# A change to a kernel

A Trainium2 kernel in raw Bass. Each change is traced through the code before it is run; then its result is given, and at the end why.

## The inputs

From the reference program:

~~~python
kernel_name = 'mk_lm_tower_d1_tok_ids1024_r4_c6f0f7'
~~~

The reference program's inputs, by name, type and shape:

~~~text
x: int32 [16, 128]
mask_BS_i2_0: int32 [16, 128]
L0_tok_W_word: float32 [30522, 256]
L0_tok_W_pos: float32 [128, 256]
L0_tok_W_seg: float32 [3, 256]
L0_tok_gamma: float32 [256]
L0_tok_beta: float32 [256]
L0_attn_Wq: float32 [256, 256]
L0_attn_Wkv: float32 [128, 256]
L0_attn_Wproj: float32 [256, 256]
L0_ffn_W_gate: float32 [256, 8]
L0_ffn_b_gate: float32 [8]
L0_ffn_W1: float32 [8, 256, 256]
L0_ffn_b1: float32 [8, 256]
L0_ffn_W2: float32 [8, 256, 256]
L0_ffn_b2: float32 [8, 256]
~~~

## The kernel

This version passes the check below. Parts that the changes do not touch are left out, as marked.

~~~python
from contextlib import ExitStack
import numpy as np
import concourse.bass as bass
from concourse import mybir
ALU = mybir.AluOpType
ACT = mybir.ActivationFunctionType
F32 = mybir.dt.float32
F32R = mybir.dt.float32r
BF16 = mybir.dt.bfloat16
I32 = mybir.dt.int32
U32 = mybir.dt.uint32
AX_X = mybir.AxisListType.X
P = 128
SEQS = 16
PAIRS = SEQS // 2
D = 256
KC = D // P
HEADS, KVH, HD = 16, 4, 16
REP = HEADS // KVH
QK = (HEADS + KVH) * HD
QKV = QK + KVH * HD
EXPERTS, TOPK = 8, 2
TOKENS = SEQS * P
CAP = TOKENS + P
SLOTS = TOKENS * TOPK // P + EXPERTS - 1
SPARE = EXPERTS - 1
ROW = D + 2
NO_TOKEN = float(1 << 20)
LN_EPS, NORM_EPS, TOK_EPS = 1e-5, 1e-6, 1e-6
MASKED = -30000.0
PADV = 160
LN_STEPS, NORM_STEPS, ROPE_STEPS, STAGE_STEPS = 14, 6, 3, 4
ROUTE_STEPS, CHOSEN_STEPS, TABLE_STEPS = 9, 2, 12
XBUF, YBUF, CBUF, RBUF = 4, 4, 8, 2
C_ID, C_COS, C_SIN = 0, 128, 144
C_ECAP, C_EID = 160, 168
C_SLOT = 176
C_THR = C_SLOT + SLOTS
C_TRI = C_THR + SEQS
C_TOK = C_TRI + EXPERTS * EXPERTS
C_HALF = C_TOK + SEQS
C_WIDTH = C_HALF + 2
B_ID, B_BEFORE, B_ONES, B_MASK = 0, 128, 256, 384
B_WIDTH = 384 + REP * P
LOADED = 13
class SlotValues:
    def __init__(self, nc, table, engine, max_val):
        self.nc, self.table, self.engine, self.max_val, self.values = nc, table, engine, max_val, {}
    def __call__(self, s):
        if s not in self.values:
            a, b = s, min(s + LOADED, SLOTS)
            _, values = self.nc.values_load_multi_w_load_instructions(
                self.table[0:1, a:b], engines=[self.engine], min_val=0, max_val=self.max_val,
                skip_runtime_bounds_check_because="the table is worked out within the bounds")
            self.values = dict(zip(range(a, b), values)) | {k: v for k, v in self.values.items() if k > a - 3}
        return self.values[s]
def attention_moe_program(nc, x_idx, seg_idx, w_word, w_pos, w_seg, gamma, beta, w_qkv, w_proj,
                          w_gate, b_gate, w1, b1, w2, b2, consts, consts_bf, out):
    x_rows = nc.dram_tensor("x_rows", (EXPERTS * CAP + SPARE * P, ROW), F32).ap()
    y_rows = nc.dram_tensor("y_rows", (TOPK * TOKENS, D), F32).ap()
    with ExitStack() as ctx:
        def sb(name, shape, dt=F32):
            return ctx.enter_context(nc.sbuf_tensor(name, shape, dt))
        def sem(name):
            return ctx.enter_context(nc.semaphore(name))
        cf = sb("cf", [P, C_WIDTH])
        cb = sb("cb", [P, B_WIDTH], BF16)
        ident = cf[:, C_ID:C_ID + P]
        gam = sb("gam", [P, D])
        bet = sb("bet", [P, D])
        bg = sb("bg", [P, EXPERTS])
# ... lines 72 to 80 left out
        wg = sb("wg", [P, KC, EXPERTS])
# ... lines 82 to 85 left out
        half = sb("half", [P, 2])
# ... lines 87 to 103 left out
        vz = sb("vz", [P, 2, 2, KVH * PADV])
        kpad = sb("kpad", [P, 2, KVH, P], F32R)
# ... lines 106 to 124 left out
        pad_rows = sb("pad_rows", [P, ROW])
# ... lines 126 to 129 left out
        cnt = sb("cnt", [P, EXPERTS])
        over = sb("over", [P, EXPERTS, SEQS])
        tiles = sb("tiles", [P, EXPERTS])
        before_e = sb("before_e", [P, EXPERTS, EXPERTS])
# ... lines 134 to 142 left out
        ps = ctx.enter_context(nc.psum_tensor("ps", [P, 8, 512], F32))
        s_const = sem("s_const")
        s_idx = sem("s_idx")
        s_pos = [sem(f"s_pos{n}") for n in range(5)]
        s_word = [sem(f"s_word{t}") for t in range(SEQS)]
        s_emb = [sem(f"s_emb{t}") for t in range(SEQS)]
        s_wraw = sem("s_wraw")
        s_w1raw, s_w2raw = sem("s_w1raw"), sem("s_w2raw")
        s_hi, s_split_hi, s_split = sem("s_hi"), sem("s_split_hi"), sem("s_split")
        s_half, s_seen0, s_nred, s_root = sem("s_half"), sem("s_seen0"), sem("s_nred"), sem("s_root")
        s_qhi = sem("s_qhi")
        s_place, s_picked, s_rstd3 = sem("s_place"), sem("s_picked"), sem("s_rstd3")
        s_init = sem("s_init")
        s_ln = sem("s_ln")
        s_rstd = sem("s_rstd")
        s_xn = sem("s_xn")
        s_xTp, s_xThi, s_xTlo = sem("s_xTp"), sem("s_xThi"), sem("s_xTlo")
        s_qkv = sem("s_qkv")
        s_sq, s_rope, s_norm, s_v = sem("s_sq"), sem("s_rope"), sem("s_norm"), sem("s_v")
# ... lines 162 to 175 left out
        s_pads = sem("s_pads")
# ... lines 177 to 186 left out
        s_mix, s_out = sem("s_mix"), sem("s_out")
        def bc(ap, n, axis):
            ap = ap.unsqueeze(axis)
            shape = list(ap.shape)
            shape[axis] = n
            return ap.broadcast_to(shape)
        def part(t, *shape):
            flat = t.rearrange("p a c -> p (a c)") if len(t.shape) == 3 else t.rearrange("p b a c -> p (b a c)")
            return flat[:, 0:shape[0] * shape[1]].rearrange("p (m n) -> p m n", m=shape[0])
# ... lines 196 to 200 left out
        POS = [(0, 2), (2, 4), (4, 8), (8, 12), (12, SEQS)]
        def bank(n, cols=512):
            return ps[:, n, 0:cols]
        S_BANK, Q_BANK, X_BANK, V_BANK, QKV_BANK = 0, 2, 4, 5, 6
        qk_ps = ps[:, QKV_BANK:QKV_BANK + 2, 0:QK]
        v_ps = ps[:, QKV_BANK:QKV_BANK + 2, QK:QKV].rearrange("p a (g d) -> p a g d", d=HD)
        y_ps = ps[:, Q_BANK:Q_BANK + 2, :].rearrange("p a (s c) -> p a s c", c=2 * HD)
        vz_v = vz.rearrange("p b a (g c) -> p b a g c", c=PADV)
        qk_n = qsin.rearrange("p a n -> p (a n)")
        q_n = qk_n[:, 0:2 * HEADS * HD].rearrange("p (s d) -> p s d", d=HD)
        k_n = qk_n[:, 2 * HEADS * HD:].rearrange("p (s d) -> p s d", d=HD)
        def q_stage(b):
            v = qst[:, b].rearrange("p a s (c l d) -> p (a s) c l d", c=2, l=2)
            return v[:, :, :, 0], v[:, :, :, 1]
        raw_f = raw.rearrange("p k e d -> p (k e d)")
        w1_f = [w1_hi.rearrange("p k n -> p (k n)"), w1_lo.rearrange("p k n -> p (k n)")]
        w2_f = [w2_hi.rearrange("p k n -> p (k n)"), w2_lo.rearrange("p k n -> p (k n)")]
        PIECES = 4
        W2_AT = (1, 2, 3, 4)
        PIECE = KC * EXPERTS * D // PIECES
        ITERATIONS = range(-2, PAIRS + 2)
        def live(p):
            return 0 <= p < PAIRS
        def write_padding(eng, first, end):
            eng.wait_ge(s_padrow, 1)
            for e in range(first, end):
                at = eng.value_load(pad_row[0:1, e:e + 1], min_val=e * CAP, max_val=e * CAP + TOKENS)
                eng.dma_start(x_rows[bass.ds(at, P), :], pad_rows[:]).then_inc(s_pads, 16)
        block = ctx.enter_context(nc.Block())
        @block.sync
        def _(sp):
            sp.dma_start(widx[:], x_idx).then_inc(s_idx, 16)
            sp.dma_start(sidx[:], seg_idx).then_inc(s_idx, 16)
            for n, (a, b) in enumerate(POS):
                if n == 1:
                    sp.dma_start(gam[:], gamma.partition_broadcast(P)).then_inc(s_const, 16)
                    sp.dma_start(bet[:], beta.partition_broadcast(P)).then_inc(s_const, 16)
                    sp.dma_start(cf[:], consts).then_inc(s_const, 16)
                    sp.dma_start(cb[:], consts_bf).then_inc(s_const, 16)
                    sp.dma_start(bg[:], b_gate.partition_broadcast(P)).then_inc(s_const, 16)
                    sp.dma_start(wg[:], w_gate.rearrange("(k p) e -> p k e", p=P)).then_inc(s_const, 16)
                    sp.wait_ge(s_emb[1], 16)
                sp.dma_start(h[:, a:b, :], bc(w_pos, b - a, 1)).then_inc(s_pos[n], 16)
            sp.wait_ge(s_hi, 4)
            for k in range(KC):
                sp.dma_start(raw[:, k], w1.rearrange("e (k p) d -> k p e d", p=P)[k]).then_inc(s_w1raw, 16)
            sp.wait_ge(s_split, 8)
            for k in range(KC):
                sp.dma_start(raw[:, k], w2.rearrange("e (k p) d -> k p e d", p=P)[k]).then_inc(s_w2raw, 16)
            sp.wait_ge(s_pv, 2 * PAIRS)
            sp.dma_start(b1_f, b1.rearrange("e d -> (e d)").partition_broadcast(P)).then_inc(s_bias, 16)
            sp.dma_start(b2_f, b2.rearrange("e d -> (e d)").partition_broadcast(P)).then_inc(s_bias, 16)
            write_padding(sp, 0, 4)
            sp.wait_ge(s_table, TABLE_STEPS)
            slot_at = SlotValues(nc, slot_row, mybir.EngineType.SP, EXPERTS * CAP + (SPARE - 1) * P)
            def load_slot(s, n):
                sp.dma_start(slot_x[:, n, :], x_rows[bass.ds(slot_at(s), P), :]).then_inc(s_slot[n], 16)
            slot_at(0)
            sp.wait_ge(s_pads, 16 * (EXPERTS + SPARE))
            for n in range(RBUF):
                sp.wait_ge(s_scat[n], 16 * 2 * TOPK * (PAIRS // RBUF))
            for s in range(XBUF):
                load_slot(s, s)
            for s in range(XBUF, SLOTS):
                sp.wait_ge(s_sxp, s - XBUF + 1)
                sp.wait_ge(s_to, s - XBUF + 1)
                load_slot(s, s % XBUF)
            for n in range(YBUF):
                sp.wait_ge(s_sent[n], 16 * len(range(n, SLOTS, YBUF)))
            back = y_rows.rearrange("(k t p) d -> t p k d", k=TOPK, p=P)
            for t in range(SEQS):
                n = t % CBUF
                if t >= CBUF:
                    sp.wait_ge(s_mix, 2 * (t - CBUF + 2 - t % 2))
                sp.dma_start(coming[:, n], back[t]).then_inc(s_back[n], 16)
        @block.gpsimd
        def _(pool):
            def gather(t, table, idx, done):
                nc.gpsimd.indirect_dma_start(
                    out=h[:, t, :], out_offset=None, in_=table,
                    in_offset=bass.IndirectOffsetOnAxis(ap=idx[:, t:t + 1], axis=0),
                    compute_op=ALU.add).then_inc(done, 16)
            def words(t):
                pool.wait_ge(s_pos[max(n for n, (a, b) in enumerate(POS) if a <= t)], 16)
                gather(t, w_word, widx, s_word[t])
            def segments(t):
                pool.wait_ge(s_word[t], 16)
                gather(t, w_seg, sidx, s_emb[t])
            pool.wait_ge(s_idx, 32)
            for t in range(2):
                words(t)
            nc.gpsimd.memset(half[:], -0.5).then_inc(s_half, 1)
            nc.gpsimd.memset(pad_rows[:, 0:D], 0.0).then_inc(s_half, 1)
            nc.gpsimd.memset(pad_rows[:, D:D + 1], NO_TOKEN).then_inc(s_half, 1)
            nc.gpsimd.memset(pad_rows[:, D + 1:ROW], 0.0).then_inc(s_half, 1)
            for t in range(2):
                segments(t)
            nc.gpsimd.memset(kpad[:].bitcast(F32), 0.0).then_inc(s_init, 1)
            nc.gpsimd.memset(vz[:], 0.0).then_inc(s_half, 1)
            pool.wait_ge(s_half, 5)
            nc.gpsimd.memset(vz_v[:, :, :, :, HD:HD + 1], 1.0).then_inc(s_init, 1)
            def power(out_ap, in_ap, done):
                nc.gpsimd.tensor_tensor(out_ap, in_ap, half[:, 0:2], ALU.pow).then_inc(done, 1)
            for i in ITERATIONS:
                if live(i - 2):
                    pool.wait_ge(s_ln3, 5 * (i - 1))
                    power(rstd3[:], var3[:], s_rstd3)
                for t in (2 * (i + 3), 2 * (i + 3) + 1):
                    if t < SEQS:
                        words(t)
                if live(i + 2):
                    p = i + 2
                    pool.wait_ge(s_ln, LN_STEPS * p + 5)
                    power(rstd[:], var_e[:], s_rstd)
                if live(i + 1):
                    pool.wait_ge(s_rope, ROPE_STEPS * (i + 2))
                    nc.gpsimd.tensor_tensor(qcos[:], qcos[:], qsin[:], ALU.add).then_inc(s_add, 1)
                if live(i + 2):
                    pool.wait_ge(s_ln, LN_STEPS * p + 14)
                    power(rstd[:], var_e[:], s_rstd)
                for t in (2 * (i + 3), 2 * (i + 3) + 1):
                    if t < SEQS:
                        segments(t)
                if live(i + 1):
                    p = i + 1
                    q_hi, q_lo = q_stage(p % 2)
                    pool.wait_ge(s_qhi, p + 1)
                    nc.gpsimd.tensor_tensor(q_lo, bc(q_n, 2, 2), q_hi.bitcast(F32), ALU.subtract).then_inc(s_qlo, 1)
                if live(i - 2):
                    p = i - 2
                    pool.wait_ge(s_dest, p + 1)
                    for t in (2 * p, 2 * p + 1):
                        for k in range(TOPK):
                            nc.gpsimd.indirect_dma_start(
                                out=x_rows, out_offset=bass.IndirectOffsetOnAxis(ap=dest[:, t, k:k + 1], axis=0),
                                in_=rows[:, t % (2 * RBUF), :], in_offset=None).then_inc(s_scat[p % RBUF], 16)
            def send(s, n):
                nc.gpsimd.indirect_dma_start(
                    out=y_rows, out_offset=bass.IndirectOffsetOnAxis(ap=to_row[:, n:n + 1], axis=0),
                    in_=slot_y[:, n, :], in_offset=None, bounds_check=TOPK * TOKENS - 1,
                    oob_is_err=False).then_inc(s_sent[n], 16)
            for s in range(SLOTS):
                pool.wait_ge(s_ys, s + 1)
                pool.wait_ge(s_to, s + 1)
                send(s, s % YBUF)
        @block.tensor
        def _(pe):
            def split_product(out_ap, lhs, rhs, start=True, stop=True):
                n = len(lhs)
                for k in range(n):
                    (ah, al), (bh, bl) = lhs[k], rhs[k]
                    nc.tensor.matmul(out_ap, ah, bh, start=start and k == 0, stop=False)
                    nc.tensor.matmul(out_ap, ah, bl, start=False, stop=False)
                    last = nc.tensor.matmul(out_ap, al, bh, start=False, stop=stop and k == n - 1)
                return last
            def transpose_pair(n, src, done):
                for k in range(KC):
                    for a in range(2):
                        c = (2 * k + a) * P
                        last = nc.tensor.transpose(ps[:, n, c:c + P], src(a)[:, k * P:(k + 1) * P], ident)
                last.then_inc(done, 1)
            def q_transposes(p, a):
                for pr in range(2):
                    m = 4 * p + 2 * a + pr
                    if pr == 0:
                        pe.wait_ge(s_qlo, p + 1)
                    if m >= 2:
                        pe.wait_ge(s_qT, m - 1)
                    for j in range(REP):
                        two = qst[:, p % 2, a, 4 * j + 2 * pr:4 * j + 2 * pr + 2, :].rearrange("p s c -> p (s c)")
                        last = nc.tensor.transpose(ps[:, Q_BANK + pr, j * P:(j + 1) * P], two.bitcast(F32), ident)
                    last.then_inc(s_qTp, 1)
            def k_transposes(p):
                pe.wait_ge(s_stage, STAGE_STEPS * (p + 1))
                if p >= 1:
                    pe.wait_ge(s_yd, 2 * p)
                for a in range(2):
                    for pr in range(2):
                        c = (2 * a + pr) * P
                        keys = kst[:, p % 2, a, 2 * pr:2 * pr + 2, :].rearrange("p g c -> p (g c)").bitcast(F32)
                        last = nc.tensor.transpose(ps[:, V_BANK, c:c + P], keys, ident)
                last.then_inc(s_kTp, 1)
            def scores(p, a, groups):
                for g in groups:
                    m = 8 * p + 4 * a + g
                    if g == 0:
                        pe.wait_ge(s_kT, 2 * (p + 1))
                        pe.wait_ge(s_const, 16 * 6)
                    pe.wait_ge(s_qT, 4 * p + 2 * a + g // 2 + 1)
                    if m >= 2:
# ... lines 391 to 395 left out
            def values(p, a, groups):
                if groups[0] == 0 and a == 0:
                    pe.wait_ge(s_kT, 2 * (p + 1))
                    pe.wait_ge(s_v, p + 1)
                    pe.wait_ge(s_init, 2)
                if groups[0] == 0 and a == 1:
                    pe.wait_ge(s_yd, 2 * p + 1)
# ... lines 403 to 408 left out
            def gate(p, n):
                pe.wait_ge(s_x2T, p + 1)
                for a in range(2):
                    for k in range(KC):
                        last = nc.tensor.matmul(ps[:, n, EXPERTS * a:EXPERTS * (a + 1)], x2T[:, k, a, :],
                                                wg[:, k, :], start=(k == 0), stop=(k == KC - 1))
                last.then_inc(s_gate, 1)
            def before(p, n):
                pe.wait_ge(s_chosen, CHOSEN_STEPS * (p + 1))
                o = ps[:, n, 0:2 * EXPERTS]
                nc.tensor.matmul(o, cb[:, B_BEFORE:B_BEFORE + P], chosen.rearrange("p a e -> p (a e)"),
                                 start=True, stop=False)
                nc.tensor.matmul(o, cb[:, B_ONES:B_ONES + P], seen.rearrange("p a e -> p (a e)"),
                                 start=False, stop=True).then_inc(s_before, 1)
            def output_transposes(p):
                for a in range(2):
                    pe.wait_ge(s_yd, 2 * p + a + 1)
                    if a == 0:
                        pe.wait_ge(s_qT, 4 * p + 6 if live(p + 1) else 4 * p + 4)
                    for j in range(REP):
                        last = nc.tensor.transpose(ps[:, Q_BANK + a, j * P:(j + 1) * P],
                                                   yd[:, a, j * P:(j + 1) * P], ident)
                    last.then_inc(s_ydT, 1)
            pe.wait_ge(s_const, 16 * 6)
            def expert_transposes(p, n):
                pe.wait_ge(s_x2, 2 * (p + 1))
                transpose_pair(n, lambda a: rows[:, 2 * (p % RBUF) + a, 0:D], s_x2Tp)
            def normalised_transposes(p):
                pe.wait_ge(s_y, 2 * (p + 1))
                if p == PAIRS - 1:
                    pe.wait_ge(s_res, p)
                elif p >= 1:
                    pe.wait_ge(s_place, p)
                transpose_pair(X_BANK, lambda a: y[:, a, :], s_yTp)
            def projection(p):
                pe.wait_ge(s_yTlo, p + 1)
                pe.wait_ge(s_yThi, p + 1)
                for a in range(2):
                    last = split_product(ps[:, X_BANK, a * D:(a + 1) * D],
                                         [(yT_hi[:, k, a, :], yT_lo[:, k, a, :]) for k in range(KC)],
                                         [(wp_hi[:, k, :], wp_lo[:, k, :]) for k in range(KC)])
                    last.then_inc(s_proj, 1)
# ... lines 451 to 514 left out
            SX, SH, ST, SY = 0, 2, 4, 6
            def slot_transposes(s, b, n):
                pe.wait_ge(s_slot[n], (s // XBUF + 1) * 16)
                if s >= 2:
                    pe.wait_ge(s_sxhi, s - 1)
                    pe.wait_ge(s_sxlo, s - 1)
                for k in range(KC):
                    last = nc.tensor.transpose(ps[:, SX + b, k * P:(k + 1) * P], slot_x[:, n, k * P:(k + 1) * P], ident)
                last.then_inc(s_sxp, 1)
            def up(s, b, col):
                pe.wait_ge(s_sxhi, s + 1)
                pe.wait_ge(s_sxlo, s + 1)
                if s >= 2:
                    pe.wait_ge(s_hid, s - 1)
                split_product(ps[:, SH + b, 0:D], [(xT_hi[:, k, b, :], xT_lo[:, k, b, :]) for k in range(KC)],
                              [(w1_hi[:, k, bass.ds(col, D)], w1_lo[:, k, bass.ds(col, D)]) for k in range(KC)]
                              ).then_inc(s_up, 1)
            def hidden_transposes(s, b):
                pe.wait_ge(s_hid, s + 1)
                if s >= 2:
                    pe.wait_ge(s_hThi, s - 1)
                    pe.wait_ge(s_hTlo, s - 1)
                for k in range(KC):
                    last = nc.tensor.transpose(ps[:, ST + b, k * P:(k + 1) * P], hid[:, b, k * P:(k + 1) * P], ident)
                last.then_inc(s_hTp, 1)
            def down(s, b, col):
                pe.wait_ge(s_hThi, s + 1)
                pe.wait_ge(s_hTlo, s + 1)
                if s >= 2:
                    pe.wait_ge(s_ys, s - 1)
                split_product(ps[:, SY + b, 0:D], [(yT_hi[:, k, b, :], yT_lo[:, k, b, :]) for k in range(KC)],
                              [(w2_hi[:, k, bass.ds(col, D)], w2_lo[:, k, bass.ds(col, D)]) for k in range(KC)]
                              ).then_inc(s_down, 1)
# ... lines 548 to 552 left out
                    slot_transposes(s + 2, s % 2, (s + 2) % XBUF)
                if 0 <= s + 1 < SLOTS:
                    up(s + 1, (s + 1) % 2, column(s + 1))
                if 0 <= s < SLOTS:
                    hidden_transposes(s, s % 2)
                if s >= 1:
                    down(s - 1, (s - 1) % 2, column(s - 1))
        @block.scalar
        def _(act):
            act.dma_start(raw_f[:, 0:KC * QKV].rearrange("p (k n) -> p k n", k=KC),
                          w_qkv.rearrange("(k p) n -> p k n", p=P)).then_inc(s_wraw, 16)
            act.dma_start(raw_f[:, KC * QKV:KC * (QKV + D)].rearrange("p (k n) -> p k n", k=KC),
                          w_proj.rearrange("(k p) n -> p k n", p=P)).then_inc(s_wraw, 16)
            def copy(out_ap, in_ap, done):
                nc.scalar.activation(out_ap, in_ap, ACT.Copy).then_inc(done, 1)
            def x_bank(n=X_BANK):
                return ps[:, n, :].rearrange("p (k a t) -> p k a t", k=KC, a=2)
            def q_copies(p, a):
                for pr in range(2):
                    m = 4 * p + 2 * a + pr
                    act.wait_ge(s_qTp, m + 1)
                    if p >= 1:
                        act.wait_ge(s_score, 8 * (p - 1) + 4 * a + 2 * pr + 2)
                    copy(qT[:, a, pr, :], bank(Q_BANK + pr), s_qT)
            def probabilities(p, a, groups):
                for g in groups:
                    m = 8 * p + 4 * a + g
                    act.wait_ge(s_score, m + 1)
                    if p >= 1 and g == 0:
                        act.wait_ge(s_pv, 2 * (p - 1) + a + 1)
                    nc.scalar.activation(prob[:, a, g, :], bank(S_BANK + g % 2), ACT.Exp,
                                         scale=float(HD) ** -0.5).then_inc(s_prob, 1)
            def outputs(p, a):
                act.wait_ge(s_pv, 2 * p + a + 1)
                if p >= 1:
                    act.wait_ge(s_ydT, 2 * (p - 1) + a + 1)
                copy(yd[:, a, :], bank(V_BANK), s_yd)
            act.preload_act_table_set("natural_log_exp_and_others")
            act.wait_ge(s_w1raw, 16 * KC)
            for c in range(PIECES):
                copy(w1_f[0][:, c * PIECE:(c + 1) * PIECE], raw_f[:, c * PIECE:(c + 1) * PIECE], s_split_hi)
            act.wait_ge(s_half, 4)
            for n in range(SPARE):
                act.dma_start(x_rows[EXPERTS * CAP + n * P:EXPERTS * CAP + (n + 1) * P, :],
                              pad_rows[:]).then_inc(s_pads, 16)
            def attention_input(p):
                act.wait_ge(s_xTp, p + 1)
                if p >= 1:
                    act.wait_ge(s_qkv, 2 * p)
                    act.wait_ge(s_xTlo, p)
                copy(xT_hi[:], x_bank(), s_xThi)
            def keys(p):
                act.wait_ge(s_kTp, p + 1)
                if p == 0:
                    act.wait_ge(s_init, 2)
                else:
                    act.wait_ge(s_score, 8 * p)
                kT = bank(V_BANK).rearrange("p (a r t) -> p a r t", a=2, r=2)
                kp = kpad.rearrange("p a (r o) t -> p a r o t", o=2)
                copy(kp[0:64, :, :, 0, :], kT[0:64], s_kT)
                copy(kp[64:128, :, :, 1, :], kT[64:128], s_kT)
            def squares_and_values(p):
                act.wait_ge(s_qkv, 2 * (p + 1))
                if p >= 1:
                    act.wait_ge(s_nred, p)
                nc.scalar.activation(sq[:], qk_ps, ACT.Square).then_inc(s_sq, 1)
                if p >= 2:
                    act.wait_ge(s_pv, 2 * (p - 1))
                if p == 0:
                    act.wait_ge(s_init, 2)
                copy(vz_v[:, p % 2, :, :, 0:HD], v_ps, s_v)
            def roots(p):
                act.wait_ge(s_norm, NORM_STEPS * p + 1)
                nc.scalar.activation(lnss[:], ss[:], ACT.Ln).then_inc(s_root, 1)
                act.wait_ge(s_root, 2 * p + 1)
                nc.scalar.activation(nrm[:], lnss[:], ACT.Exp, scale=0.5).then_inc(s_root, 1)
            def expert_input(p, n):
                act.wait_ge(s_x2Tp, p + 1)
                if p >= 1:
                    act.wait_ge(s_gate, p)
                copy(x2T[:], x_bank(n), s_x2T)
            def projection_input(p):
                act.wait_ge(s_yTp, p + 1)
                if p >= 1:
                    act.wait_ge(s_proj, 2 * p)
                    act.wait_ge(s_yTlo, p)
                copy(yT_hi[:], x_bank(), s_yThi)
            for i in range(-2, PAIRS):
# ... lines 641 to 655 left out
                if live(i):
                    q_copies(i, 1)
                    outputs(i, 0)
                    probabilities(i, 1, range(0, KVH))
                if live(i + 1):
                    act.wait_ge(s_stage, STAGE_STEPS * (i + 1) + 2)
                    if i >= 1:
                        act.wait_ge(s_qTp, 4 * i)
                    copy(q_stage((i + 1) % 2)[0], bc(q_n, 2, 2), s_qhi)
                if i in W2_AT:
                    c = W2_AT.index(i)
                    act.wait_ge(s_w2raw, 16 * KC)
                    copy(w2_f[0][:, c * PIECE:(c + 1) * PIECE], raw_f[:, c * PIECE:(c + 1) * PIECE], s_split_hi)
                if live(i - 1):
                    projection_input(i - 1)
                if live(i):
                    outputs(i, 1)
            projection_input(PAIRS - 1)
            expert_input(PAIRS - 2, S_BANK)
            expert_input(PAIRS - 1, S_BANK + 1)
            write_padding(act, 4, EXPERTS)
            def slot_copy(dst, n, done):
                copy(dst, ps[:, n, 0:D].rearrange("p (k t) -> p k t", k=KC), done)
            for s in range(-2, SLOTS):
                if s + 2 < SLOTS:
# ... lines 681 to 699 left out
        def _(dve):
            V = nc.vector
            def lo_part(dst, n, hi, done):
                V.tensor_tensor(dst, ps[:, n, :].rearrange("p (k a t) -> p k a t", k=KC, a=2), hi.bitcast(F32),
                                ALU.subtract).then_inc(done, 1)
            dve.wait_ge(s_wraw, 32)
            for n, (hi, lo, a, b) in enumerate(((wq_hi, wq_lo, 0, KC * QKV), (wp_hi, wp_lo, KC * QKV, KC * (QKV + D)))):
                V.tensor_copy(hi.rearrange("p k n -> p (k n)"), raw_f[:, a:b]).then_inc(s_hi, 1)
                dve.wait_ge(s_hi, 2 * n + 1)
                V.tensor_tensor(lo.rearrange("p k n -> p (k n)"), raw_f[:, a:b],
                                hi.rearrange("p k n -> p (k n)").bitcast(F32), ALU.subtract).then_inc(s_hi, 1)
            V.memset(seen[:], 0.0).then_inc(s_seen0, 1)
            def low_weights(parts, c, high):
                a, b = c * PIECE, (c + 1) * PIECE
                dve.wait_ge(s_split_hi, high)
                V.tensor_tensor(parts[1][:, a:b], raw_f[:, a:b], parts[0][:, a:b].bitcast(F32), ALU.subtract).then_inc(s_split, 2)
            def statistics(src, bn_, mv_, var_, eps, steps, base):
                for a in range(2):
                    V.bn_stats(bn_[:, a, :], src(a)).then_inc(steps, 1)
                for a in range(2):
                    dve.wait_ge(steps, base + 1 + a)
                    V.bn_aggr(mv_[:, a, :], bn_[:, a, :]).then_inc(steps, 1)
                dve.wait_ge(steps, base + 4)
                V.tensor_scalar(var_[:], mv_[:, :, 1], eps, None, ALU.add).then_inc(steps, 1)
            def embedding_norms(p, step):
                base = LN_STEPS * p
                pair = h[:, 2 * p:2 * p + 2, :]
                if step == 0:
                    for a in range(2):
                        dve.wait_ge(s_emb[2 * p + a], 16)
                    statistics(lambda a: pair[:, a, :], bn, mv, var_e, TOK_EPS, s_ln, base)
                if step == 1:
                    if p == 0:
                        dve.wait_ge(s_const, 16 * 6)
                    for a in range(2):
                        V.scalar_tensor_tensor(pair[:, a, :], pair[:, a, :], mv[:, a, 0:1], gam[:], ALU.subtract,
                                               ALU.mult).then_inc(s_ln, 1)
                if step in (2, 3):
                    a = step - 2
                    dve.wait_ge(s_rstd, 2 * p + 1)
                    dve.wait_ge(s_ln, base + 6 + a)
                    V.scalar_tensor_tensor(pair[:, a, :], pair[:, a, :], rstd[:, a:a + 1], bet[:], ALU.mult,
                                           ALU.add).then_inc(s_ln, 1)
                if step in (4, 5):
                    a = step - 4
                    dve.wait_ge(s_ln, base + 8 + a)
                    V.bn_stats(bn[:, a, :], pair[:, a, :]).then_inc(s_ln, 1)
                if step == 6:
                    for a in range(2):
                        dve.wait_ge(s_ln, base + 10 + a)
                        V.bn_aggr(mv[:, a, :], bn[:, a, :]).then_inc(s_ln, 1)
                    dve.wait_ge(s_ln, base + 13)
                    V.tensor_scalar(var_e[:], mv[:, :, 1], LN_EPS, None, ALU.add).then_inc(s_ln, 1)
                if step == 7:
                    dve.wait_ge(s_rstd, 2 * p + 2)
                    if p >= 2:
                        dve.wait_ge(s_xTp, p - 1)
                    for a in range(2):
                        V.tensor_scalar(xn[:, p % 2, a, :], pair[:, a, :], mv[:, a, 0:1], rstd[:, a:a + 1],
                                        ALU.subtract, ALU.mult).then_inc(s_xn, 1)
# ... lines 760 to 763 left out
            def rotate(p):
                dve.wait_ge(s_v, p + 1)
                if p >= 1:
                    dve.wait_ge(s_qlo, p)
                V.tensor_tensor(heads(qcos[:]), heads(qk_ps), cos, ALU.mult).then_inc(s_rope, 1)
                V.tensor_tensor(heads(qsin[:])[:, :, :, 0:8], heads(qk_ps)[:, :, :, 8:16], sin_a, ALU.mult).then_inc(s_rope, 1)
                V.tensor_tensor(heads(qsin[:])[:, :, :, 8:16], heads(qk_ps)[:, :, :, 0:8], sin_b, ALU.mult).then_inc(s_rope, 1)
            def squared_norms(p):
                dve.wait_ge(s_sq, p + 1)
                V.tensor_reduce(ss[:], sq.rearrange("p a (s d) -> p (a s) d", d=HD), AX_X, ALU.add).then_inc(s_nred, 1)
            def guard(p):
                dve.wait_ge(s_nred, p + 1)
                V.tensor_scalar(ss[:], ss[:], 1e-18, None, ALU.max).then_inc(s_norm, 1)
            def heron(p, step):
                dve.wait_ge(s_norm, NORM_STEPS * p + 1 + step)
                if step == 0:
                    dve.wait_ge(s_root, 2 * p + 2)
                    ins = V.reciprocal(inv[:], nrm[:])
                if step == 1:
                    ins = V.tensor_tensor(inv[:], inv[:], ss[:], ALU.mult)
                if step == 2:
                    ins = V.tensor_tensor(inv[:], inv[:], nrm[:], ALU.add)
                if step == 3:
                    ins = V.tensor_scalar(inv[:], inv[:], 0.5, NORM_EPS, ALU.mult, ALU.add)
                if step == 4:
                    ins = V.reciprocal(rn[:], inv[:])
                ins.then_inc(s_norm, 1)
            def stage(p):
                dve.wait_ge(s_norm, NORM_STEPS * (p + 1))
                dve.wait_ge(s_add, p + 1)
                rn_v = bc(rn.rearrange("p (a s) -> p a s", a=2), HD, 3)
                V.tensor_tensor(k_n.rearrange("p (a s) d -> p a s d", a=2), heads(qcos[:])[:, :, HEADS:], rn_v[:, :, HEADS:],
                                ALU.mult).then_inc(s_stage, 1)
                V.tensor_tensor(q_n.rearrange("p (a s) d -> p a s d", a=2), heads(qcos[:])[:, :, 0:HEADS], rn_v[:, :, 0:HEADS],
                                ALU.mult).then_inc(s_stage, 1)
                base = STAGE_STEPS * p
                b = p % 2
                if p >= 2:
                    dve.wait_ge(s_kTp, p - 1)
                k = bc(k_n, 2, 2)
                kv = kst[:, b].rearrange("p a g (l c d) -> p (a g) l c d", l=2, c=2)
                dve.wait_ge(s_stage, base + 1)
                V.tensor_copy(kv[:, :, 0], k).then_inc(s_stage, 1)
                dve.wait_ge(s_stage, base + 3)
                V.tensor_tensor(kv[:, :, 1], k, kv[:, :, 0].bitcast(F32), ALU.subtract).then_inc(s_stage, 1)
            def normalise_outputs(p):
                dve.wait_ge(s_ydT, 2 * (p + 1))
                V.reciprocal(rden.rearrange("p (a s) -> p a s", a=2), y_ps[:, :, :, HD]).then_inc(s_y, 1)
                dve.wait_ge(s_y, 2 * p + 1)
                if p >= 1:
                    dve.wait_ge(s_yTp, p)
                V.tensor_tensor(heads(y[:]), y_ps[:, :, :, 0:HD], bc(rden.rearrange("p (a s) -> p a s", a=2), HD, 3),
                                ALU.mult).then_inc(s_y, 1)
            def residual(p):
                dve.wait_ge(s_proj, 2 * (p + 1))
                x = h[:, 2 * p:2 * p + 2, :]
                V.tensor_tensor(x, x, ps[:, X_BANK, :].rearrange("p (a d) -> p a d", a=2), ALU.add).then_inc(s_res, 1)
                dve.wait_ge(s_res, p + 1)
                statistics(lambda a: h[:, 2 * p + a, :], bn3, mv3, var3, LN_EPS, s_ln3, 5 * p)
            def expert_input(p):
                dve.wait_ge(s_rstd3, p + 1)
                if p >= RBUF:
                    dve.wait_ge(s_scat[p % RBUF], 16 * 2 * TOPK * (p // RBUF))
                for a in range(2):
                    V.tensor_scalar(rows[:, 2 * (p % RBUF) + a, 0:D], h[:, 2 * p + a, :], mv3[:, a, 0:1], rstd3[:, a:a + 1],
                                    ALU.subtract, ALU.mult).then_inc(s_x2, 1)
            def route(p, n):
                base, r = ROUTE_STEPS * p, 2 * (p % RBUF)
                dve.wait_ge(s_gate, p + 1)
                V.tensor_tensor(sco[:], ps[:, n, 0:2 * EXPERTS].rearrange("p (a e) -> p a e", a=2),
                                bc(bg[:], 2, 1), ALU.add).then_inc(s_route, 1)
                dve.wait_ge(s_route, base + 1)
                for a in range(2):
                    V.max(top[:, 2 * p + a, :], sco[:, a, :]).then_inc(s_route, 1)
                for a in range(2):
                    dve.wait_ge(s_route, base + 2 + a)
                    V.max_index(topi[:, a, :], top[:, 2 * p + a, :], sco[:, a, :]).then_inc(s_route, 1)
                dve.wait_ge(s_route, base + 5)
                V.tensor_copy(topf[:], topi[:, :, 0:TOPK]).then_inc(s_route, 1)
                V.tensor_copy(rows[:, r:r + 2, D], cf[:, C_TOK + 2 * p:C_TOK + 2 * p + 2]).then_inc(s_route, 1)
                V.tensor_copy(rows[:, r:r + 2, D + 1], topi[:, :, 0]).then_inc(s_route, 1)
                dve.wait_ge(s_route, base + 6)
                ids = bc(bc(cf[:, C_EID:C_EID + EXPERTS], TOPK, 1), 2, 1)
                V.tensor_tensor(pick[:], ids, bc(topf[:], EXPERTS, 3), ALU.is_equal).then_inc(s_route, 1)
                cbase = CHOSEN_STEPS * p
                if p == 0:
                    dve.wait_ge(s_seen0, 1)
                else:
                    dve.wait_ge(s_before, p)
                    V.tensor_tensor(seen[:, 0, :], seen[:, 1, :], chosen[:, 1, :], ALU.add).then_inc(s_seen0, 1)
                    dve.wait_ge(s_seen0, p + 1)
                dve.wait_ge(s_route, base + 9)
                V.tensor_tensor(chosen[:], pick[:, :, 0, :], pick[:, :, 1, :], ALU.add).then_inc(s_chosen, 1)
                dve.wait_ge(s_chosen, cbase + 1)
                V.tensor_tensor(seen[:, 1, :], seen[:, 0, :], chosen[:, 0, :], ALU.add).then_inc(s_chosen, 1)
            def places(p, n):
                dve.wait_ge(s_before, p + 1)
                V.tensor_tensor(place[:], ps[:, n, 0:2 * EXPERTS].rearrange("p (a e) -> p a e", a=2),
                                bc(cf[:, C_ECAP:C_ECAP + EXPERTS], 2, 1), ALU.add).then_inc(s_place, 1)
                dve.wait_ge(s_place, p + 1)
                V.tensor_tensor(picked[:], pick[:], bc(place[:], TOPK, 2), ALU.mult).then_inc(s_picked, 1)
                dve.wait_ge(s_picked, 2 * p + 1)
                V.tensor_reduce(destf[:], picked[:], AX_X, ALU.add).then_inc(s_picked, 1)
                dve.wait_ge(s_picked, 2 * p + 2)
                V.tensor_copy(dest[:, 2 * p:2 * p + 2, :], destf[:]).then_inc(s_dest, 1)
            def projection_input(p):
                dve.wait_ge(s_yThi, p + 1)
                if p >= 1:
                    dve.wait_ge(s_proj, 2 * p)
                lo_part(yT_lo[:], X_BANK, yT_hi[:], s_yTlo)
            for i in range(-2, PAIRS):
# ... lines 875 to 888 left out
                if live(p):
                    squared_norms(p)
                    rotate(p)
                    guard(p)
                for step in range(5):
                    if live(p):
                        heron(p, step)
                    if live(i + 2):
                        embedding_norms(i + 2, step + 2)
                if i == -1:
                    for c in range(PIECES):
                        low_weights(w1_f, c, c + 1)
                if live(p):
                    stage(p)
                if live(i + 2):
                    embedding_norms(i + 2, 7)
                if live(i - 2):
                    route(i - 2, X_BANK)
                    places(i - 2, X_BANK)
                if i in W2_AT:
                    low_weights(w2_f, W2_AT.index(i), PIECES + W2_AT.index(i) + 1)
                if live(i - 1):
                    projection_input(i - 1)
                    residual(i - 1)
            normalise_outputs(PAIRS - 1)
            expert_input(PAIRS - 2)
            projection_input(PAIRS - 1)
            residual(PAIRS - 1)
            route(PAIRS - 2, S_BANK)
            places(PAIRS - 2, S_BANK)
# ... lines 919 to 922 left out
            def table(ins):
                ins.then_inc(s_table, 1)
                steps[0] += 1
                dve.wait_ge(s_table, steps[0])
            slots = cf[:, C_SLOT:C_SLOT + SLOTS]
            dve.wait_ge(s_before_all, 1)
            V.tensor_copy(cnt[:], ps[:, X_BANK, 0:EXPERTS]).then_inc(s_cnt, 1)
            dve.wait_ge(s_cnt, 1)
            V.tensor_tensor(pad_row[:], cnt[:], cf[:, C_ECAP:C_ECAP + EXPERTS], ALU.add).then_inc(s_padrow, 1)
            table(V.tensor_tensor(over[:], bc(cnt[:], SEQS, 2), bc(cf[:, C_THR:C_THR + SEQS], EXPERTS, 1), ALU.is_gt))
            table(V.tensor_reduce(tiles[:], over[:], AX_X, ALU.add))
# ... lines 934 to 945 left out
            def slot_lo(dst, n, hi, done):
                V.tensor_tensor(dst, ps[:, n, 0:D].rearrange("p (k t) -> p k t", k=KC), hi.bitcast(F32),
                                ALU.subtract).then_inc(done, 1)
# ... lines 949 to 993 left out
def constants():
    cf = np.zeros((P, C_WIDTH), np.float32)
# ... lines 996 to 998 left out
    cf[:, C_COS:C_COS + HD] = np.tile(np.cos(angle), 2)
# ... lines 1000 to 1006 left out
    cb = np.zeros((P, B_WIDTH), np.float32)
# ... lines 1008 to 1010 left out
    cb[:, B_MASK:] = np.tile(np.where(np.arange(P)[:, None] > np.arange(P), MASKED, 0.0), REP)
    return cf, cb.astype(mybir.dt.np(BF16))
def kernel(**inputs):
# ... lines 1014 to 1017 left out
    w_qkv = np.concatenate([wq, a["L0_attn_Wkv"]], 0).T
    w_proj = a["L0_attn_Wproj"].T.reshape(KVH, REP, HD, D).transpose(1, 0, 2, 3).reshape(D, D)
    cf, cb = constants()
# ... lines 1021 to 1028 left out
    args = [nc.dram_tensor(k, v.shape, mybir.dt.from_np(v.dtype), kind="ExternalInput").ap() for k, v in arrays.items()]
    out = nc.dram_tensor("out", (SEQS, P, D), F32, kind="ExternalOutput").ap()
# ... lines 1031 to 1034 left out
~~~

## The check

Each version is built for the chip and then run in the instruction-level simulator with its race detector on. The run must end, and the outputs must be finite and agree with the reference within bounds. A version can fail by a data race, a semaphore race, a deadlock, NaN or inf, wrong values, a read of memory that it has not written, or a refusal by the build. The simulator fills memory that was never written with NaN and refuses most reads of bytes that still belong to an earlier tile.

## Change 1, to the kernel above

~~~diff
--- before.py
+++ after.py
@@ -149,7 +149,7 @@
         s_wraw = sem("s_wraw")
         s_w1raw, s_w2raw = sem("s_w1raw"), sem("s_w2raw")
         s_hi, s_split_hi, s_split = sem("s_hi"), sem("s_split_hi"), sem("s_split")
-        s_half, s_seen0, s_nred, s_root = sem("s_half"), sem("s_seen0"), sem("s_nred"), sem("s_root")
+        s_filled, s_half, s_seen0, s_nred, s_root = sem("s_filled"), sem("s_half"), sem("s_seen0"), sem("s_nred"), sem("s_root")
         s_qhi = sem("s_qhi")
         s_place, s_picked, s_rstd3 = sem("s_place"), sem("s_picked"), sem("s_rstd3")
         s_init = sem("s_init")
@@ -215,8 +215,7 @@
         raw_f = raw.rearrange("p k e d -> p (k e d)")
         w1_f = [w1_hi.rearrange("p k n -> p (k n)"), w1_lo.rearrange("p k n -> p (k n)")]
         w2_f = [w2_hi.rearrange("p k n -> p (k n)"), w2_lo.rearrange("p k n -> p (k n)")]
-        PIECES = 4
-        W2_AT = (1, 2, 3, 4)
+        PIECES = PAIRS // 2
         PIECE = KC * EXPERTS * D // PIECES
         ITERATIONS = range(-2, PAIRS + 2)
         def live(p):
@@ -230,17 +229,18 @@
         @block.sync
         def _(sp):
             sp.dma_start(widx[:], x_idx).then_inc(s_idx, 16)
+            def positions(n):
+                a, b = POS[n]
+                sp.dma_start(h[:, a:b, :], bc(w_pos, b - a, 1)).then_inc(s_pos[n], 16)
+            positions(0)
             sp.dma_start(sidx[:], seg_idx).then_inc(s_idx, 16)
-            for n, (a, b) in enumerate(POS):
-                if n == 1:
-                    sp.dma_start(gam[:], gamma.partition_broadcast(P)).then_inc(s_const, 16)
-                    sp.dma_start(bet[:], beta.partition_broadcast(P)).then_inc(s_const, 16)
-                    sp.dma_start(cf[:], consts).then_inc(s_const, 16)
-                    sp.dma_start(cb[:], consts_bf).then_inc(s_const, 16)
-                    sp.dma_start(bg[:], b_gate.partition_broadcast(P)).then_inc(s_const, 16)
-                    sp.dma_start(wg[:], w_gate.rearrange("(k p) e -> p k e", p=P)).then_inc(s_const, 16)
-                    sp.wait_ge(s_emb[1], 16)
-                sp.dma_start(h[:, a:b, :], bc(w_pos, b - a, 1)).then_inc(s_pos[n], 16)
+            sp.dma_start(raw_f[:, 0:KC * QKV].rearrange("p (k n) -> p k n", k=KC),
+                         w_qkv.rearrange("(k p) n -> p k n", p=P)).then_inc(s_wraw, 16)
+            positions(1)
+            sp.dma_start(gam[:], gamma.partition_broadcast(P)).then_inc(s_const, 16)
+            sp.dma_start(bet[:], beta.partition_broadcast(P)).then_inc(s_const, 16)
+            for n in range(2, len(POS)):
+                positions(n)
             sp.wait_ge(s_hi, 4)
             for k in range(KC):
                 sp.dma_start(raw[:, k], w1.rearrange("e (k p) d -> k p e d", p=P)[k]).then_inc(s_w1raw, 16)
@@ -256,7 +256,7 @@
             def load_slot(s, n):
                 sp.dma_start(slot_x[:, n, :], x_rows[bass.ds(slot_at(s), P), :]).then_inc(s_slot[n], 16)
             slot_at(0)
-            sp.wait_ge(s_pads, 16 * (EXPERTS + SPARE))
+            sp.wait_ge(s_pads, 16 * (EXPERTS + 1))
             for n in range(RBUF):
                 sp.wait_ge(s_scat[n], 16 * 2 * TOPK * (PAIRS // RBUF))
             for s in range(XBUF):
@@ -290,28 +290,26 @@
             for t in range(2):
                 words(t)
             nc.gpsimd.memset(half[:], -0.5).then_inc(s_half, 1)
-            nc.gpsimd.memset(pad_rows[:, 0:D], 0.0).then_inc(s_half, 1)
-            nc.gpsimd.memset(pad_rows[:, D:D + 1], NO_TOKEN).then_inc(s_half, 1)
-            nc.gpsimd.memset(pad_rows[:, D + 1:ROW], 0.0).then_inc(s_half, 1)
             for t in range(2):
                 segments(t)
-            nc.gpsimd.memset(kpad[:].bitcast(F32), 0.0).then_inc(s_init, 1)
-            nc.gpsimd.memset(vz[:], 0.0).then_inc(s_half, 1)
-            pool.wait_ge(s_half, 5)
-            nc.gpsimd.memset(vz_v[:, :, :, :, HD:HD + 1], 1.0).then_inc(s_init, 1)
+            for t in range(2, 4):
+                words(t)
+            pool.wait_ge(s_half, 1)
             def power(out_ap, in_ap, done):
                 nc.gpsimd.tensor_tensor(out_ap, in_ap, half[:, 0:2], ALU.pow).then_inc(done, 1)
             for i in ITERATIONS:
                 if live(i - 2):
                     pool.wait_ge(s_ln3, 5 * (i - 1))
                     power(rstd3[:], var3[:], s_rstd3)
-                for t in (2 * (i + 3), 2 * (i + 3) + 1):
-                    if t < SEQS:
-                        words(t)
                 if live(i + 2):
                     p = i + 2
                     pool.wait_ge(s_ln, LN_STEPS * p + 5)
                     power(rstd[:], var_e[:], s_rstd)
+                for t in (2 * (i + 3), 2 * (i + 3) + 1):
+                    if 4 <= t < SEQS:
+                        words(t)
+                if i == -2:
+                    nc.gpsimd.memset(kpad[:].bitcast(F32), 0.0).then_inc(s_init, 1)
                 if live(i + 1):
                     pool.wait_ge(s_rope, ROPE_STEPS * (i + 2))
                     nc.gpsimd.tensor_tensor(qcos[:], qcos[:], qsin[:], ALU.add).then_inc(s_add, 1)
@@ -321,6 +319,13 @@
                 for t in (2 * (i + 3), 2 * (i + 3) + 1):
                     if t < SEQS:
                         segments(t)
+                if i == -2:
+                    nc.gpsimd.memset(vz[:], 0.0).then_inc(s_filled, 1)
+                    nc.gpsimd.memset(pad_rows[:, 0:D], 0.0).then_inc(s_filled, 1)
+                    nc.gpsimd.memset(pad_rows[:, D:D + 1], NO_TOKEN).then_inc(s_filled, 1)
+                    nc.gpsimd.memset(pad_rows[:, D + 1:ROW], 0.0).then_inc(s_filled, 1)
+                    pool.wait_ge(s_filled, 4)
+                    nc.gpsimd.memset(vz_v[:, :, :, :, HD:HD + 1], 1.0).then_inc(s_init, 1)
                 if live(i + 1):
                     p = i + 1
                     q_hi, q_lo = q_stage(p % 2)
@@ -559,10 +564,13 @@
                     down(s - 1, (s - 1) % 2, column(s - 1))
         @block.scalar
         def _(act):
-            act.dma_start(raw_f[:, 0:KC * QKV].rearrange("p (k n) -> p k n", k=KC),
-                          w_qkv.rearrange("(k p) n -> p k n", p=P)).then_inc(s_wraw, 16)
+            act.preload_act_table_set("natural_log_exp_and_others")
+            act.dma_start(cf[:], consts).then_inc(s_const, 16)
+            act.dma_start(cb[:], consts_bf).then_inc(s_const, 16)
             act.dma_start(raw_f[:, KC * QKV:KC * (QKV + D)].rearrange("p (k n) -> p k n", k=KC),
                           w_proj.rearrange("(k p) n -> p k n", p=P)).then_inc(s_wraw, 16)
+            act.dma_start(bg[:], b_gate.partition_broadcast(P)).then_inc(s_const, 16)
+            act.dma_start(wg[:], w_gate.rearrange("(k p) e -> p k e", p=P)).then_inc(s_const, 16)
             def copy(out_ap, in_ap, done):
                 nc.scalar.activation(out_ap, in_ap, ACT.Copy).then_inc(done, 1)
             def x_bank(n=X_BANK):
@@ -587,14 +595,6 @@
                 if p >= 1:
                     act.wait_ge(s_ydT, 2 * (p - 1) + a + 1)
                 copy(yd[:, a, :], bank(V_BANK), s_yd)
-            act.preload_act_table_set("natural_log_exp_and_others")
-            act.wait_ge(s_w1raw, 16 * KC)
-            for c in range(PIECES):
-                copy(w1_f[0][:, c * PIECE:(c + 1) * PIECE], raw_f[:, c * PIECE:(c + 1) * PIECE], s_split_hi)
-            act.wait_ge(s_half, 4)
-            for n in range(SPARE):
-                act.dma_start(x_rows[EXPERTS * CAP + n * P:EXPERTS * CAP + (n + 1) * P, :],
-                              pad_rows[:]).then_inc(s_pads, 16)
             def attention_input(p):
                 act.wait_ge(s_xTp, p + 1)
                 if p >= 1:
@@ -662,10 +662,14 @@
                     if i >= 1:
                         act.wait_ge(s_qTp, 4 * i)
                     copy(q_stage((i + 1) % 2)[0], bc(q_n, 2, 2), s_qhi)
-                if i in W2_AT:
-                    c = W2_AT.index(i)
-                    act.wait_ge(s_w2raw, 16 * KC)
-                    copy(w2_f[0][:, c * PIECE:(c + 1) * PIECE], raw_f[:, c * PIECE:(c + 1) * PIECE], s_split_hi)
+                if i == 0:
+                    act.wait_ge(s_filled, 4)
+                    act.dma_start(x_rows[EXPERTS * CAP:, :].rearrange("(n p) c -> p n c", p=P),
+                                  bc(pad_rows[:], SPARE, 1)).then_inc(s_pads, 16)
+                if live(i):
+                    parts, c = (w1_f, w2_f)[i // PIECES], i % PIECES
+                    act.wait_ge((s_w1raw, s_w2raw)[i // PIECES], 16 * KC)
+                    copy(parts[0][:, c * PIECE:(c + 1) * PIECE], raw_f[:, c * PIECE:(c + 1) * PIECE], s_split_hi)
                 if live(i - 1):
                     projection_input(i - 1)
                 if live(i):
@@ -895,9 +899,6 @@
                         heron(p, step)
                     if live(i + 2):
                         embedding_norms(i + 2, step + 2)
-                if i == -1:
-                    for c in range(PIECES):
-                        low_weights(w1_f, c, c + 1)
                 if live(p):
                     stage(p)
                 if live(i + 2):
@@ -905,8 +906,8 @@
                 if live(i - 2):
                     route(i - 2, X_BANK)
                     places(i - 2, X_BANK)
-                if i in W2_AT:
-                    low_weights(w2_f, W2_AT.index(i), PIECES + W2_AT.index(i) + 1)
+                if live(i):
+                    low_weights((w1_f, w2_f)[i // PIECES], i % PIECES, i + 1)
                 if live(i - 1):
                     projection_input(i - 1)
                     residual(i - 1)
~~~

### Trace

1. The hunks in order.
- Semaphores: `s_filled` is added.
- `PIECES = PAIRS // 2`; `W2_AT` goes.
- SP start: `positions(n)` into `h`, w_qkv into `raw_f`, `gam` and `bet`; the `s_emb[1]` wait goes.
- SP end: `s_pads` target becomes `16 * (EXPERTS + 1)`.
- Pool prologue: fills of `pad_rows`, `kpad`, `vz` leave; `words(2)`, `words(3)` enter; `s_half` target 1.
- Pool loop: `words` moves behind the first `power`; `kpad` memset at i = -2.
- Pool loop: `vz`, `pad_rows` and ones memsets at i = -2, on `s_filled`.
- Scalar start: table preload first, then DMAs of `cf`, `cb`, w_proj, `bg`, `wg`.
- Scalar: early w1 split and seven spare-pad DMAs go.
- Scalar loop: one spare-pad DMA at i = 0; a weight piece per live i.
- DVE: early w1 low parts go; one piece per live i.

2. Semaphore and constants. PAIRS = 8, so `PIECES` is 4 as before and `PIECE` is 2·8·256/4 = 1024. One more semaphore is added beside those printed. No SBUF buffer grows.

3. SP and scalar start. Do the split DMA queues break a partial count? `s_const` gets 2·16 from SP and 4·16 from scalar, 96, and the printed waits are all `16 * 6`, the total. `s_wraw` gets 16 from each, and DVE waits 32. `s_idx` is waited at 32, its total. The Trainium skill says queues give no completion order and only the full count means landed; each wait takes the full count. The two raw ranges, [0, KC*QKV) and onward, are disjoint.

4. Positions. `s_emb[1]` no longer delays `positions(1)`. `h[:, 2:4]` has no other writer until `words(2)`, which waits `s_pos[1]` at 16; `words(4)` picks n = 2, and t = 12 picks n = 4. `gather` still waits for each tile's base value, and `segments(t)` waits `s_word[t]`. The removed wait protected no bytes, since t = 0 and 1 lie in another piece.

5. Pool prologue and first trips. `half` is written, then `pool.wait_ge(s_half, 1)`; only one increment of it remains in the printed code. At i = -2 Pool waits `s_ln` 5: DVE step 0 of pair 0 needs `s_emb[0]` and `s_emb[1]`, issued before the loop. Then the `kpad` memset, and `s_ln` 14, which needs `s_rstd` 1 already sent and `s_const` 96, which no engine holds up. `words` skips t = 2, 3 through `4 <= t`, and `segments(2)`, `segments(3)` follow the prologue's words. At i = -1, t = 4, 5 run; the last tiles 14, 15 run at i = 4. Each tile gets one word and one segment gather.

6. Can Pool and the others hold each other at the start? Scalar `squares_and_values(0)` waits `s_init` 2, which comes at the end of Pool's i = -2 trip. That trip depends on SP positions, DVE's pair 0 norms and its own gathers, none of which needs values of pair 0. DVE `embedding_norms(1, 0)` needs `s_emb[2]`, `s_emb[3]`, also issued in that trip. No cycle.

7. Fills. The ones in `vz_v` must land after zeros: `s_filled` gets four increments and Pool waits 4 before the ones memset. `s_init` 2 needs both `kpad` and ones. `keys(0)`, `squares_and_values(0)` and `values` wait 2. So the scalar writes into `vz_v` and `kpad` come after every fill.

8. `pad_rows` readers. The scalar spare DMA waits `s_filled` 4. `write_padding` on SP waits only `s_padrow`; is the fill ordered? `s_init`'s second increment follows Pool's wait on all fills, scalar's `s_v` follows `s_init`, DVE `rotate` waits `s_v`, and `s_padrow` comes far later on DVE. Ordered.

9. Spare DMA shapes. `x_rows[EXPERTS*CAP:, :]` has 7·128 rows; the view is [128, 7, 258]. `bc(pad_rows[:], SPARE, 1)` is [128, 7, 258] with a zero step in the source, whose partition stays in dim 0. The Trainium skill allows a repeating source. Each destination is named once. `s_pads` now totals 16·8 + 16 = 144, equal to `16 * (EXPERTS + 1)`.

10. Weight pieces on scalar and DVE. For i = 0..3, `i // PIECES` is 0 and c = 0..3; for i = 4..7 it is 1 with c = 0..3. `s_split_hi` reaches i + 1 at trip i, and `low_weights` waits i + 1. `s_split` rises by 2, reaching 8 at i = 3, exactly when all w1 high copies and low parts have read `raw`; SP then loads w2. At i = 4 scalar waits `s_w2raw` 32. No w1 piece is read after overwriting.

11. Does i = 0 or i = 4 deadlock? At i = 0 scalar waits `s_w1raw`, needing `s_hi` 4, sent at DVE's start. Its copy follows `s_stage` of pair 1, which DVE issues before `low_weights`. At i = 4 scalar needs `s_split` 8 from DVE's trip 3, whose partner `s_split_hi` 4 scalar has already sent. DVE's later `projection_input(i - 1)` waits `s_yThi`, which scalar sends after the copy: same order on both engines. At i = 7 the stage wait falls away and nothing new is needed.

12. Late readers. The w2 low part now ends at i = 7 rather than i = 4. Do experts read early? `up` and `down` wait `s_sxlo` and `s_hTlo`, and `s_sxhi`, `s_hThi`; their producers lie behind the loops. The DVE and scalar slot work being after trip 7, the weights are done.

13. Buffers reusing `raw`. SP writes `b1_f` and `b2_f` after `s_pv` 16, while the i = 7 piece may still read `raw`. Their definitions are left out. They hold 2·2048 floats, and `prob[:, a, g, :]` has 2·4·512 elements, whose last reader is what `s_pv` counts; that fits `prob` rather than `raw`. This cannot be closed from print, but no printed line shows a conflict.

14. Weighing. No fault follows from the printed lines. The riskiest new access is the late split of `raw` against the w2 load; `sp.wait_ge(s_split, 8)` closes it. The residual doubt is the unseen home of `b1_f`. The forecast is a pass.

Verdict before the run: it passes the check (chance of passing: 86 in 100).

### Result

The version passed the check.

## Why change 1 passed

A near version failed with a data race:

~~~text
RaceCondition: Single-core race (core 0)
READ(half) without proper synchronization with prior op WRITE(half) which is Pool instruction #7, but this READ is only synchronized with Pool instructions through #4.
Prior Instruction I-517 :  PL Memset out=[dt.float32@half_set:[[2, 128], [1, 2]]] mode=Const constant=3204448256  update:S[s_half]++1
Current Instruction I-535 :  PL TensorTensor wait:S[s_ln]>=5 out=[dt.float32@rstd_set:[[2, 128], [1, 2]]] in=[dt.float32@var_e_set:[[2, 128], [1, 2]], dt.float32@half_set:[[2, 128], [1, 2]]] op=AluOpType.pow  update:S[s_rstd]++1
~~~

From that version to this one:

~~~diff
--- before.py
+++ after.py
@@ -150,5 +150,5 @@
         s_w1raw, s_w2raw = sem("s_w1raw"), sem("s_w2raw")
         s_hi, s_split_hi, s_split = sem("s_hi"), sem("s_split_hi"), sem("s_split")
-        s_half, s_seen0, s_nred, s_root = sem("s_half"), sem("s_seen0"), sem("s_nred"), sem("s_root")
+        s_filled, s_half, s_seen0, s_nred, s_root = sem("s_filled"), sem("s_half"), sem("s_seen0"), sem("s_nred"), sem("s_root")
         s_qhi = sem("s_qhi")
         s_place, s_picked, s_rstd3 = sem("s_place"), sem("s_picked"), sem("s_rstd3")
@@ -295,4 +295,5 @@
             for t in range(2, 4):
                 words(t)
+            pool.wait_ge(s_half, 1)
             def power(out_ap, in_ap, done):
                 nc.gpsimd.tensor_tensor(out_ap, in_ap, half[:, 0:2], ALU.pow).then_inc(done, 1)
@@ -320,9 +321,9 @@
                         segments(t)
                 if i == -2:
-                    nc.gpsimd.memset(vz[:], 0.0).then_inc(s_half, 1)
-                    nc.gpsimd.memset(pad_rows[:, 0:D], 0.0).then_inc(s_half, 1)
-                    nc.gpsimd.memset(pad_rows[:, D:D + 1], NO_TOKEN).then_inc(s_half, 1)
-                    nc.gpsimd.memset(pad_rows[:, D + 1:ROW], 0.0).then_inc(s_half, 1)
-                    pool.wait_ge(s_half, 5)
+                    nc.gpsimd.memset(vz[:], 0.0).then_inc(s_filled, 1)
+                    nc.gpsimd.memset(pad_rows[:, 0:D], 0.0).then_inc(s_filled, 1)
+                    nc.gpsimd.memset(pad_rows[:, D:D + 1], NO_TOKEN).then_inc(s_filled, 1)
+                    nc.gpsimd.memset(pad_rows[:, D + 1:ROW], 0.0).then_inc(s_filled, 1)
+                    pool.wait_ge(s_filled, 4)
                     nc.gpsimd.memset(vz_v[:, :, :, :, HD:HD + 1], 1.0).then_inc(s_init, 1)
                 if live(i + 1):
@@ -663,5 +664,5 @@
                     copy(q_stage((i + 1) % 2)[0], bc(q_n, 2, 2), s_qhi)
                 if i == 0:
-                    act.wait_ge(s_half, 5)
+                    act.wait_ge(s_filled, 4)
                     act.dma_start(x_rows[EXPERTS * CAP:, :].rearrange("(n p) c -> p n c", p=P),
                                   bc(pad_rows[:], SPARE, 1)).then_inc(s_pads, 16)
~~~

The easiest place to break was `half`. Pool fills it with `memset(half[:], -0.5)`, and `power` on Pool reads `half[:, 0:2]`. The kernel before the change had `pool.wait_ge(s_half, 5)` ahead of the loop. It was written for the zeros under the ones in `vz_v`, but it also covered `half`. The change moves those fills into trip i = -2, after that trip's `power` calls. The new line `pool.wait_ge(s_half, 1)` before the loop is what now covers `half`. At that point only the memset of `half` has raised `s_half`.

The near version lacks that line and waits `s_half` 5 only after the fills. Its message names the pair: I-517, the Memset of `half`, and I-535, the TensorTensor writing `rstd`, which waits only `S[s_ln]>=5`. DVE's statistics say nothing about `half`, so Pool order alone stood between the two. The rule comes from the message: a Pool read of a Pool write needs a wait that covers the write or an explicit drain between them.

The move to `s_filled` keeps the later fills on their own count. Whether `s_half` 1 and a later `s_half` 5 on one semaphore would also pass is not run.

On a chip. No chip run of this version is shown, and a pass in the simulator leaves that open.

The trace in hindsight. The forecast was right. Step 5 quotes the deciding line, "then `pool.wait_ge(s_half, 1)`", and counts its single increment. It does not say that the line replaces the cover the old wait on 5 gave `half`, and step 14 ranks the `raw` split as riskiest instead.



Steps 12 and 13 rest on left-out lines: the slot producers and the home of `b1_f` and `b2_f`. That the biases fit `prob` is a guess, since neither its type nor the alias is printed. The pass settles for the simulator that the SP bias loads do not race with the last piece's reads of `raw`, and that the late w2 pieces reach the experts in time.

To carry over. When a change moves Pool fills and the wait behind them past other Pool work, list every buffer that the old wait covered, and check that each Pool reader left in front still has a wait covering its write.
